# A change to a kernel

A Trainium2 kernel in raw Bass. Each change is traced through the code before it is run; then its result is given, and at the end why.

## The inputs

From the reference program:

~~~python
kernel_name = 'mk_decoder_preln_d1_seqx_r8_9c7a1d'
~~~

The reference program's inputs, by name, type and shape:

~~~text
x: float32 [4, 512, 128]
ctx_768: float32 [4, 32, 96]
L0_attn_W_q: float32 [128, 128]
L0_attn_W_dkv: float32 [128, 32]
L0_attn_W_uk: float32 [32, 128]
L0_attn_W_uv: float32 [32, 128]
L0_attn_W_o: float32 [128, 128]
L0_attn_ln_gamma: float32 [32]
L0_attn_ln_beta: float32 [32]
L0_xattn_Wq: float32 [128, 512]
L0_xattn_Wk: float32 [96, 512]
L0_xattn_Wv: float32 [96, 512]
L0_xattn_Wo: float32 [512, 128]
L0_xattn_bo: float32 [128]
L0_ffn_w_gate: float32 [352, 128]
L0_ffn_w_up: float32 [352, 128]
L0_ffn_w_down: float32 [128, 352]
~~~

## The kernel

This version passes the check below. Parts that the changes do not touch are left out, as marked.

~~~python
import concourse.bass as bass
from concourse import mybir
from contextlib import ExitStack
B, S, DM = 4, 512, 128
P = 128
NT = S // P
H, HD = 16, 8
LAT = 32
NG, GH = 4, 4
XH, XD, XK, CW = 8, 64, 32, 96
XI = XH * XD
FF = 352
BLK = 16
FFB = FF // BLK
WALL = 3 * P + 3 * P + FF
R = 4
RX = R + 1
G2 = 2
EPS = 1e-5
SCALE = float(HD) ** -0.5
# ... lines 21 to 26 stand in the diff
K_PARTS = [(0, 0, 0), (1, 1), (2,)]
MX_BANK, PV_BANK = 4, 7
ORDERS = [[(0, 0), (0, 1), (1, 0), (1, 1), (2, 0), (2, 1), (3, 0), (3, 1)],
# ... lines 30 to 32 left out
SUBS = [(b, i, half) for b in range(B) for i, half in ORDERS[b]]
# ... lines 34 to 37 left out
def before(counts):
    return [sum(counts[:n]) for n in range(len(counts) + 1)]
MAXES = before([2 * PAIRS[i] for _, i, _ in SUBS])
SCORES = before([i + 1 for _, i, _ in SUBS])
FIRST_OF = [min(u for u, (_, _, half) in enumerate(SUBS) if SUBS[u][0] == b and half == h) for b in range(B) for h in range(2)]
LAST_OF = [max(u for u, (_, _, half) in enumerate(SUBS) if SUBS[u][0] == b and half == h) for b in range(B) for h in range(2)]
ROWS = sorted((max(u for u, sub in enumerate(SUBS) if sub[:2] == (b, t)) + 1, t) for b in range(B) for t in range(NT))
# ... lines 45 to 51 stand in the diff
PAIR_AT = {0: [-105], 1: [-105, -85], 2: [-105, -90, -75, -60], 3: [-105, -85, -65, -45]}
MAX_AT = {0: [-104, -103], 1: [-104, -103, -84, -83], 2: [-104, -103, -89, -88, -74, -73, -59, -58], 3: [-104, -103, -84, -83, -64, -63, -44, -43]}
PARTS_AT = {0: [-82, -80], 1: [-62, -60], 2: [-42, -40], 3: [-22, -20]}
# ... lines 55 to 67 left out
PROJECT_AT_0 = {"stats": -40, "mv": -38, "var": -36, "rstd": -34, "xn": -20, "xnT_mm": 0, "xnT": 1, "lat_mm": 10, "lat": 11,
                "rope0": 12, "cos0": 13, "swap0": 14, "sin0": 24, "lat_stats": 20, "lat_mv": 21, "lat_var": 22,
                "lat_rstd": 23, "latn": 23, "latT_mm": 30, "latT": 31, "rope1": 40, "cos1": 42, "swap1": 44,
                "sin1": 46, "sum0": 41, "high0": 42, "rest0": 45, "mid0": 47, "low0": 50, "sum1": 49, "high1": 50,
# ... lines 72 to 88 stand in the diff
                  L0_xattn_bo, L0_ffn_w_gate, L0_ffn_w_up, L0_ffn_w_down, rope_cos, rope_sin, out0):
    f32, bf16, i32 = mybir.dt.float32, mybir.dt.bfloat16, mybir.dt.int32
    ALU, ACT, AX = mybir.AluOpType, mybir.ActivationFunctionType, mybir.AxisListType
    parts_dram = nc.dram_tensor("parts_dram", (2, 6, H * HD, S), bf16).ap()
    ctx = ExitStack()
    with ctx:
        def sb(name, shape, dt=f32):
            return ctx.enter_context(nc.sbuf_tensor(name, shape, dt))
        def pb(name, cols=512, dt=f32):
            return ctx.enter_context(nc.psum_tensor(name, [P, cols], dt))
        space = sb("space", [P, SPACE])
        used = {"early": 0, "late": 0}
        def carve(user, shape):
            size = 1
            for d in shape[1:]:
                size *= d
# ... lines 105 to 115 left out
        def late(shape):
            return carve("late", shape)
# ... lines 118 to 125 left out
        wo = sb("wo", [P, DM])
        gamma = sb("gamma", [LAT, 1])
        beta = sb("beta", [LAT, 1])
        bo = sb("bo", [P, DM])
        cos = sb("cos", [P, S])
        sin = sb("sin", [P, S])
        context = early([B * XK, CW])
        contextT = early([CW, B * XK])
        kx = early([P, 2, XI // P, B * XK])
        vx = early([P, 2, XI // P, B * XK])
        xwqT = early([P, XI // P, DM])
# ... lines 137 to 139 left out
        wraw = early([P, WALL])
        wnorm = early([P, WALL])
        wexp = early([P, WALL])
# ... lines 143 to 148 stand in the diff
        wdT = sb("wdT", [P, 3, DM])
        ident = sb("ident", [P, P])
        identb = sb("identb", [P, P], bf16)
        centre = sb("centre", [P, P])
# ... lines 153 to 156 left out
        xin = sb("xin", [P, B, NT, DM])
# ... lines 158 to 162 left out
        xn = sb("xn", [P, NT, DM])
# ... lines 164 to 172 left out
        turned = sb("turned", [P, 2, 2, S])
        roped, rest = turned[:, :, 0, :], turned[:, :, 1, :]
# ... lines 175 to 181 left out
        probs = [sb(f"probs{i}", [P, NT, HH, P]) for i in range(G2)]
        oT = sb("oT", [P, G2, 2 * P])
# ... lines 184 to 190 stand in the diff
        rstd2 = sb("rstd2", [P, R])
        xn2T = late([P, R, P])
        xmax = sb("xmax", [P, R, XH])
        xsh = late([P, R, XH, XK])
        xexp = late([P, R, XH, XK])
# ... lines 196 to 212 stand in the diff
        gated = late([P, R, FF])
        hid = late([P, R, FF])
        scaleh = sb("scaleh", [P, R, FFB])
        reciph = sb("reciph", [P, R, FFB])
        dqhT = late([P, R, 3 * P])
        outr = sb("outr", [P, NT, DM])
# ... lines 219 to 221 left out
        pvp = pb("pvp")
        misc = [pb(f"misc{i}") for i in range(2)]
# ... lines 224 to 230 stand in the diff
            parts_stored0 parts_stored1 q_half0 q_half1 k_half0 k_half1
# ... lines 232 to 239 stand in the diff
        stored = [sem(f"stored{t}") for t in range(NT)]
        def wait(eng, name, value):
            if not isinstance(value, int):
                eng.wait_ge(s[name], value)
                eng.nop(nofuse=True)
            elif value > 0:
                eng.wait_ge(s[name], value)
# ... lines 247 to 250 left out
        def blocks(ap):
            return ap.rearrange("p (a c) -> p a c", c=BLK)
        def spread(ap, n):
            return ap.unsqueeze(2).to_broadcast([P, ap.shape[1], n])
        def rope_sum(eng, ops, b, side):
            n = 2 * b + side
            wait(eng, "turned_d", n + 1)
# ... lines 258 to 285 left out
        def _(sp):
# ... lines 287 to 302 left out
            def load_stacks(b, half):
# ... lines 304 to 306 left out
                if b == 0:
                    wait(sp, "ones_ready", 2)
# ... lines 309 to 327 left out
            sp.dma_start(wdkv[:, :], L0_attn_W_dkv).then_inc(s["attn_w_loaded"], 16)
            sp.dma_start(wq_in[:, :], L0_attn_W_q).then_inc(s["attn_w_loaded"], 16)
            sp.wait_ge(s["zeros_ready"], 1)
            sp.dma_start(wuk_in[0:LAT, :], L0_attn_W_uk).then_inc(s["attn_w_loaded"], 16)
            sp.dma_start(wuv[0:LAT, :], L0_attn_W_uv).then_inc(s["attn_w_loaded"], 16)
            for dst, src in ((context[:, :], ctx_768.rearrange("b k c -> (b k) c")), (xwq[:, :], L0_xattn_Wq),
# ... lines 334 to 336 left out
                sp.dma_start(dst, src).then_inc(s["xattn_w_loaded"], 16)
            for at, src in ((0, L0_ffn_w_gate), (3 * P, L0_ffn_w_up)):
                sp.dma_start(wraw[:, at:at + 2 * P].rearrange("p (c k) -> p c k", c=2),
                             src[0:2 * P].rearrange("(c p) k -> p c k", p=P)).then_inc(s["ffn_w_loaded"], 16)
                sp.dma_start(wraw[0:FF - 2 * P, at + 2 * P:at + 3 * P], src[2 * P:FF]).then_inc(s["ffn_w_loaded"], 16)
            sp.dma_start(wraw[:, 6 * P:WALL], L0_ffn_w_down).then_inc(s["ffn_w_loaded"], 16)
# ... lines 343 to 357 left out
            for t in range(NT):
                sp.wait_ge(stored[t], 16 * B)
        @block.gpsimd
        def _(pool):
# ... lines 362 to 364 left out
            g.memset(wraw[:, :], 0.0).then_inc(s["zeros_ready"], 1)
# ... lines 366 to 368 left out
            g.memset(causal[:, :], 0.0).then_inc(s["consts_ready"], 1)
            pool.wait_ge(s["consts_ready"], 1)
# ... lines 371 to 375 left out
            g.memset(latT[:, :], 0.0).then_inc(s["consts_ready"], 1)
            pool.wait_ge(s["consts_ready"], 2)
            g.tensor_scalar(centre[:, :], ident[:, :], 1.0 / DM, None, ALU.subtract).then_inc(s["centre_ready"], 1)
            def variance(mv, var, name, sl, n):
                wait(pool, "mv" + name, n + 1)
                g.tensor_scalar(var[:, sl], mv[:, sl, 1], EPS, None, ALU.add).then_inc(s["var" + name], 1)
# ... lines 382 to 389 left out
            def max_low(u):
                pool.wait_ge(s["nhigh_d"], u + 1)
                g.tensor_tensor(nparts[:, u % G2, :, 1, :], rmax[:, u % G2, :, :], nparts[:, u % G2, :, 0, :], ALU.subtract)\
                    .then_inc(s["nlow_d"], 1)
            def round_off(norm, expo, sum_name, round_name, n):
                wait(pool, sum_name, n + 1)
                g.tensor_tensor(norm, norm, expo, ALU.subtract).then_inc(s[round_name], 1)
            def scale_back(norm, scale, dst, round_name, dq_name, n):
                wait(pool, round_name, n + 1)
                g.tensor_tensor(blocks(dst), blocks(norm), spread(scale, BLK), ALU.mult).then_inc(s[dq_name], 1)
            def row(k, step):
                r = k % R
                if step == "var2":
                    variance(mv2, var2, "2_d", slice(r, r + 1), k)
                if step == "rstd2":
                    deviation(var2, rstd2, "2_d", slice(r, r + 1), k)
                if step == "xprob":
                    wait(pool, "xrden_d", k + 1)
                    wait(pool, "xprobT_mm", k - R + 1)
# ... lines 409 to 433 stand in the diff
                if step == "var":
                    variance(mv1, var1, "1_d", slice(0, NT), b)
                if step == "rstd":
                    deviation(var1, rstd1, "1_d", slice(0, NT), b)
                if step == "lat_var":
                    variance(mvl, varl, "l_d", slice(0, NT), b)
# ... lines 440 to 445 stand in the diff
                        part_rest(pool, g, b, side)
                    if step == f"low{side}":
                        part_low(pool, g, b, side)
            def weights(step):
                if step == "bias":
                    pool.wait_ge(s["set_evac"], 8)
                    pool.wait_ge(s["xattn_w_loaded"], 16 * 6)
                    g.tensor_scalar(bo[:, :], bo[:, :], 1.0 / XH, None, ALU.mult).then_inc(s["bias_d"], 1)
                    pool.wait_ge(s["bias_d"], 1)
# ... lines 455 to 460 stand in the diff
                if step == "norm":
                    pool.wait_ge(s["w_recip"], 1)
                    g.tensor_tensor(blocks(wnorm[:, :]), blocks(wraw[:, :]), spread(wrecip[:, :], BLK), ALU.mult)\
                        .then_inc(s["w_norm"], 1)
                if step == "round":
                    round_off(wnorm[:, :], wexp[:, :], "w_sum", "w_round", 0)
                if step == "dq":
                    scale_back(wnorm[:, :], wscale[:, :], wraw[:, :], "w_round", "w_dq", 0)
# ... lines 469 to 481 left out
        def _(act):
            def copy(dst, src, scale=1.0):
                return nc.scalar.activation(dst, src, ACT.Copy, scale=scale)
            for dst, src in ((gamma[:, :], L0_attn_ln_gamma.rearrange("(p a) -> p a", a=1)),
                             (beta[:, :], L0_attn_ln_beta.rearrange("(p a) -> p a", a=1)),
                             (cos[:, :], rope_cos), (sin[:, :], rope_sin), (wo[:, :], L0_attn_W_o)):
                act.dma_start(dst, src).then_inc(s["attn_w_loaded"], 16)
            def high_part(b, side):
# ... lines 490 to 492 left out
                copy(parts[:, side, 0, :], roped[:, side, :]).then_inc(s["high_d"], 1)
            def mid_part(b, side):
                n = 2 * b + side
                wait(act, "rest_d", n + 1)
                copy(parts[:, side, 1, :], rest[:, side, :]).then_inc(s["mid_d"], 1)
            def norm_rows(src, dst, shift, rstd, done):
                for t in range(NT):
                    last = nc.scalar.activation(dst[:, t, :], src[:, t, :], ACT.Identity, bias=shift[:, t:t + 1],
                                                scale=rstd[:, t:t + 1])
                last.then_inc(s[done], 1)
            def project(b, step):
                if step == "xn" and b > 0:
                    act.wait_ge(s["shift1_d"], b)
                    act.wait_ge(s["xnT_mm"], b)
                    norm_rows(xin[:, b], xn, shift1, rstd1, "xn_d")
                if step == "latn" and b > 0:
                    act.wait_ge(s["shiftl_d"], b)
                    act.wait_ge(s["latT_mm"], b)
                    norm_rows(lat, latn, shiftl, rstdl, "latn_d")
                if step == "xnT":
                    act.wait_ge(s["xnT_mm"], b + 1)
                    copy(xnT[:, :], misc[0][:, :]).then_inc(s["xnT_d"], 1)
# ... lines 515 to 519 left out
                if step == "latT":
                    act.wait_ge(s["latT_mm"], b + 1)
                    wait(act, "v_mm", b)
                    nc.scalar.activation(latT[0:LAT, :], misc[0][0:LAT, :], ACT.Identity, bias=beta[:, :],
                                         scale=gamma[:, :]).then_inc(s["latT_d"], 1)
                for side in range(2):
                    if step == f"swap{side}":
# ... lines 527 to 529 left out
                        copy(turned[P // 2:P, side, 1, :], banks[MX_BANK][0:P // 2, :]).then_inc(s["swapped_d"], 1)
# ... lines 531 to 536 left out
            def values_in(b):
                act.wait_ge(s["v_mm"], b + 1)
                if b == 0:
                    act.wait_ge(s["va_ready"], 2)
# ... lines 541 to 543 left out
            def set_up(step):
                m = misc[0]
                act.wait_ge(s["set_mm"], step + 1)
                if step == 0:
                    copy(contextT[:, :], m[0:CW, 0:P]).then_inc(s["set_evac"], 1)
                elif step in (1, 2):
# ... lines 550 to 552 left out
                    copy(dst[XD:P, 1, :, :], src[XD:P]).then_inc(s["set_evac"], 1)
                elif step == 3:
                    copy(xwqT[:, :, :], m[:, :].rearrange("p (c k) -> p c k", c=XI // P)).then_inc(s["set_evac"], 1)
# ... lines 556 to 560 left out
                elif step in (6, 7):
                    copy(vwo[:, step - 6, :, :], m[:, :].rearrange("p (b n) -> p b n", b=B)).then_inc(s["set_evac"], 1)
                elif step in (8, 9):
                    copy(wguT[:, step - 8, :], m[:, 0:FF]).then_inc(s["set_evac"], 1)
                else:
                    copy(wdT[:, 0:2, :], m[:, 0:2 * P].rearrange("p (c n) -> p c n", c=2))
                    copy(wdT[0:FF - 2 * P, 2, :], m[0:FF - 2 * P, 2 * P:3 * P]).then_inc(s["set_evac"], 1)
# ... lines 568 to 574 left out
            def max_high(u):
                act.wait_ge(s["rmax_d"], MAXES[u + 1])
                wait(act, "nrows_mm", u - 1)
                copy(nparts[:, u % G2, :, 0, :], rmax[:, u % G2, :, :]).then_inc(s["nhigh_d"], 1)
            def max_rows(u):
                act.wait_ge(s["nrows_mm"], u + 1)
                wait(act, "nrows_placed" + str(u % 2), 32 * (u // 2))
                copy(nrows[:, u % G2, :], banks[MX_BANK + 2][0:2 * HH, 0:P // 2].bitcast(bf16)).then_inc(s["nrows_d"], 1)
            def values_out(u):
                act.wait_ge(s["pv_mm"], u + 1)
                wait(act, "oTT_mm", u - 1)
                copy(oT[:, u % G2, :], pvp[:, 0:2 * P]).then_inc(s["oT_d"], 1)
            def row(k, step):
                r = k % R
                if step == "attT":
                    act.wait_ge(s["attT_mm"], k + 1)
                    wait(act, "o_mm", k - R + 1)
# ... lines 592 to 603 stand in the diff
                        act.wait_ge(stored[k % NT], 16 * (k // NT))
# ... lines 605 to 611 stand in the diff
                    wait(act, "xprob_d", k - R + 1)
                    act.wait_ge(s["rstd2_d"], k + 1)
                    nc.scalar.activation(xexp[:, r, :, :], xsh[:, r, :, :], ACT.Exp, scale=rstd2[:, r:r + 1])\
# ... lines 615 to 626 stand in the diff
                    nc.scalar.activation(tanh[:, r, :], banks[bank_of(k, 1)][:, 0:FF], ACT.Tanh, scale=0.5)\
                        .then_inc(s["tanh_d"], 1)
                if step == "dqhT":
                    act.wait_ge(s["dqhT_mm"], k + 1)
                    wait(act, "down_mm", k - R + 1)
                    copy(dqhT[:, r, 0:2 * P], banks[bank_of(k, 1)][:, 0:2 * P])
                    copy(dqhT[0:FF - 2 * P, r, 2 * P:3 * P], banks[bank_of(k, 1)][0:FF - 2 * P, 2 * P:3 * P])\
                        .then_inc(s["dqhT_d"], 1)
            act.wait_ge(s["consts_ready"], 1)
            nc.scalar.activation(warm[:, :], halfneg[:, :], ACT.Exp)
            copy(ks[HALF + 32:P, :, :].rearrange("p c n -> p (c n)"),
                 halfneg[HALF + 32:P, 0:1].to_broadcast([32, NSTACK * HH // 2 * S]), 2.0).then_inc(s["ones_ready"], 1)
            act.wait_ge(s["attn_w_loaded"], 16 * 9)
            act.wait_ge(s["consts_ready"], 2)
            for tick in range(START, END):
                for n, i in due_slots["exp"].get(tick, ()):
# ... lines 643 to 652 left out
                if tick - 2 in SET_UP_AT:
                    if SET_UP_AT.index(tick - 2) == 1:
                        act.wait_ge(s["cross_ready"], 1)
# ... lines 656 to 660 left out
        def _(dve):
            v = nc.vector
            def row_stats(src, stats, name, tiles, n, places=None):
                for t, at in zip(tiles, places or tiles):
                    last = v.bn_stats(stats[:, t, :], src[:, at, :])
                last.then_inc(s["stats" + name], 1)
            def row_moments(stats, mv, name, tiles, n):
                wait(dve, "stats" + name, n + 1)
                for t in tiles:
                    last = v.bn_aggr(mv[:, t, :], stats[:, t, :])
                last.then_inc(s["mv" + name], 1)
            def norm_rows(src, dst, mv, rstd, name, tiles, n, done, places=None):
                wait(dve, "rstd" + name, n + 1)
                for t, at in zip(tiles, places or tiles):
                    last = v.tensor_scalar(dst[:, t, :], src[:, at, :], mv[:, t, 0:1], rstd[:, t:t + 1],
                                           ALU.subtract, ALU.mult)
                last.then_inc(s[done], 1)
            def block_max(src, scale, max_name):
                v.tensor_reduce(scale, blocks(src), axis=AX.X, op=ALU.max, apply_absolute_value=True)\
# ... lines 680 to 686 stand in the diff
            def exponent(norm, expo, norm_name, exp_name, n):
                wait(dve, norm_name, n + 1)
                v.tensor_scalar(expo.bitcast(i32), norm.bitcast(i32), 0x7F800000, None, ALU.bitwise_and)\
                    .then_inc(s[exp_name], 1)
            def rounding(expo, exp_name, clamp_name, n):
                wait(dve, exp_name, n + 1)
                v.tensor_scalar(expo, expo, 1.0, ROUND, ALU.max, ALU.mult).then_inc(s[clamp_name], 1)
# ... lines 694 to 699 stand in the diff
                wait(dve, "low_d", n - 1)
                v.tensor_tensor(turned[:, side, 0, :], banks[MX_BANK][:, :], cos[:, :], ALU.mult)\
                    .then_inc(s["cos_d"], 1)
            def turn_sin(b, side):
                n = 2 * b + side
                dve.wait_ge(s["swapped_d"], n + 1)
                v.tensor_tensor(turned[:, side, 1, :], turned[:, side, 1, :], sin[:, :], ALU.mult)\
                    .then_inc(s["turned_d"], 1)
            def project(b, step):
                if step == "stats":
                    dve.wait_ge(x_loaded[b], 16)
                    row_stats(xin[:, b], stats1, "1_d", range(NT), b)
                if step == "mv":
                    row_moments(stats1, mv1, "1_d", range(NT), b)
                if step == "xn" and b == 0:
                    norm_rows(xin[:, 0], xn, mv1, rstd1, "1_d", range(NT), 0, "xn_d")
                if step == "shift":
                    wait(dve, "rstd1_d", b + 1)
                    wait(dve, "xn_d", b)
                    v.scalar_tensor_tensor(shift1[:, :], mv1[:, :, 0], -1.0, rstd1[:, :], ALU.mult, ALU.mult)\
                        .then_inc(s["shift1_d"], 1)
                if step == "lat_stats":
                    dve.wait_ge(s["lat_d"], b + 1)
                    row_stats(lat, statsl, "l_d", range(NT), b)
                if step == "lat_mv":
                    row_moments(statsl, mvl, "l_d", range(NT), b)
                if step == "latn" and b == 0:
                    norm_rows(lat, latn, mvl, rstdl, "l_d", range(NT), 0, "latn_d")
                if step == "lat_shift":
                    wait(dve, "rstdl_d", b + 1)
                    wait(dve, "latn_d", b)
                    v.scalar_tensor_tensor(shiftl[:, :], mvl[:, :, 0], -1.0, rstdl[:, :], ALU.mult, ALU.mult)\
                        .then_inc(s["shiftl_d"], 1)
# ... lines 733 to 739 stand in the diff
                        rope_sum(dve, v, 0, side)
                    if step == f"rest{side}":
                        part_rest(dve, v, 0, side)
                    if step == f"low{side}":
                        part_low(dve, v, 0, side)
            def sorted_weights():
                for dst, src in ((wq, wq_in), (wuk, wuk_in)):
                    last = v.tensor_copy(dst[:, :].rearrange("p (d h) -> p d h", d=HD),
# ... lines 748 to 753 stand in the diff
                    dve.wait_ge(s["va_ready"], 1)
                    v.memset(va[:, :, :, HD:HD + 1], 1.0).then_inc(s["va_ready"], 1)
                if step == "sorted":
                    dve.wait_ge(s["attn_w_loaded"], 16 * 9)
                    sorted_weights()
                if step == "max":
                    dve.wait_ge(s["ffn_w_loaded"], 16 * 5)
                    block_max(wraw[:, :], wscale[:, :], "w_max")
                if step == "scale":
# ... lines 763 to 765 left out
                if step == "exp":
                    exponent(wnorm[:, :], wexp[:, :], "w_norm", "w_exp", 0)
                if step == "clamp":
                    rounding(wexp[:, :], "w_exp", "w_clamp", 0)
                if step == "sum":
                    add_rounding(wnorm[:, :], wexp[:, :], "w_clamp", "w_sum", 0)
            def max_unit(u, m):
# ... lines 773 to 778 left out
                for e in range(k):
                    c = m // 2 * k + e
                    last = v.tensor_tensor_reduce(out=summed[:, n % 2, e * w:(e + 1) * w],
                                                  in0=mxp[n % 3][:, e * w:(e + 1) * w], in1=causal[:, S - w:S],
                                                  scale=1.0, scalar=NEG, op0=ALU.add, op1=ALU.max,
                                                  accum_out=rmax[:, u % G2, m % 2, c:c + 1])
# ... lines 785 to 790 left out
            def normalise(u):
# ... lines 792 to 796 left out
                v.tensor_tensor(att[:, b % G2, i, HH * half:HH * half + HH, :].rearrange("p (h r) d -> p r h d", r=2),
                                o[:, :, :, 0:HD], total.to_broadcast([P, 2, HH // 2, HD]), ALU.mult)\
                    .then_inc(s["att_d"], 1)
            def row(k, step):
                r = k % R
# ... lines 802 to 808 stand in the diff
                    dve.wait_ge(s["sim_mm"], k + 1)
                    v.tensor_reduce(xmax[:, r, :], sim, axis=AX.X, op=ALU.max).then_inc(s["xmax_d"], 1)
                if step == "xsh":
                    dve.wait_ge(s["xmax_d"], k + 1)
                    wait(dve, "xexp_d", k - R + 1)
                    v.tensor_tensor(xsh[:, r, :, :], sim, spread(xmax[:, r, :], XK), ALU.subtract)\
                        .then_inc(s["xsh_d"], 1)
                if step == "xden":
                    dve.wait_ge(s["xexp_d"], k + 1)
                    v.tensor_reduce(xden[:, r, :], xexp[:, r, :, :], axis=AX.X, op=ALU.add).then_inc(s["xden_d"], 1)
                if step == "xrden":
# ... lines 820 to 851 stand in the diff
                    dve.wait_ge(s["up_mm"], k + 1)
                    wait(dve, "dqhT_mm", k - R + 1)
                    v.scalar_tensor_tensor(hid[:, r, :], gated[:, r, :], 0.5, banks[bank_of(k, 1)][:, 0:FF], ALU.mult,
                                           ALU.mult).then_inc(s["hid_d"], 1)
                if step == "maxh":
                    dve.wait_ge(s["hid_d"], k + 1)
                    wait(dve, "dqh_d", k - R + 1)
                    block_max(hid[:, r, :], scaleh[:, r, :], "maxh_d")
                if step == "scaleh":
# ... lines 861 to 872 stand in the diff
                    if i == 4:
                        sum_recip(n)
# ... lines 875 to 885 left out
        def _(pe):
            mm, tr = nc.tensor.matmul, nc.tensor.transpose
# ... lines 888 to 893 left out
            def project(b, step):
# ... lines 895 to 900 left out
                if step == "lat_mm":
                    pe.wait_ge(s["xnT_d"], b + 1)
                    if b == 0:
                        pe.wait_ge(s["attn_w_loaded"], 16 * 9)
# ... lines 905 to 932 left out
            def set_up(step):
                if step == 0:
                    pe.wait_ge(s["xattn_w_loaded"], 16 * 6)
                if step == 3:
                    pe.wait_ge(s["centre_ready"], 1)
# ... lines 938 to 1019 left out
            def values_turned(u):
                pe.wait_ge(s["oT_d"], u + 1)
                m = claim(PV_BANK, "att_d", u + 1)
                for r in range(2):
                    last = tr(m[:, r * P:(r + 1) * P], oT[:, u % G2, r * P:(r + 1) * P], ident[:, :])
                last.then_inc(s["oTT_mm"], 1)
            def row(k, step):
                r, b, t = k % R, k // NT, ROW_TILE[k]
                if step == "attT_mm":
                    pe.wait_ge(s["att_d"], ROW_READY[k])
                    m = claim(bank_of(k, 0), "attT_d", k + 1)
                    tr(m[:, 0:P], att[:, b % G2, t, :, :].rearrange("p h d -> p (h d)"), ident[:, :])\
                        .then_inc(s["attT_mm"], 1)
                if step == "o_mm":
                    pe.wait_ge(s["attT_d"], k + 1)
                    m = claim(bank_of(k, 0), "x1_d", k + 1)
                    mm(m[:, 0:DM], ident[:, :], xin[:, b, t, :], start=True, stop=False)
                    mm(m[:, 0:DM], attT[:, r, :], wo[:, :], start=False, stop=True).then_inc(s["o_mm"], 1)
# ... lines 1038 to 1044 stand in the diff
                    mm(m[:, 0:XH * XK], xn2T[:, r, :], wqk[:, b, :, :].rearrange("p h k -> p (h k)"),
                       start=True, stop=True).then_inc(s["sim_mm"], 1)
                if step == "xprobT_mm":
                    pe.wait_ge(s["xprob_d"], k + 1)
                    m = claim(bank_of(k, 0), "xprobT_d", k + 1)
                    for c in range(2):
                        last = tr(m[:, c * P:(c + 1) * P], xprob[:, r, c * P:(c + 1) * P], ident[:, :])
                    last.then_inc(s["xprobT_mm"], 1)
# ... lines 1053 to 1063 stand in the diff
                    pe.wait_ge(s["dqx_d"], k + 1)
                    m = claim(bank_of(k, 1), "dqxT_d", k + 1)
                    tr(m[:, 0:P], dqx[:, r, :], ident[:, :]).then_inc(s["dqxT_mm"], 1)
                if step == "gate":
                    pe.wait_ge(s["dqxT_d"], k + 1)
                    m = claim(bank_of(k, 1), "gated_d", k + 1)
                    mm(m[:, 0:FF], dqxT[:, r, :], wguT[:, 0, :], start=True, stop=True).then_inc(s["gate_mm"], 1)
                if step == "up":
                    m = claim(bank_of(k, 1), "hid_d", k + 1)
                    mm(m[:, 0:FF], dqxT[:, r, :], wguT[:, 1, :], start=True, stop=True).then_inc(s["up_mm"], 1)
                if step == "dqhT_mm":
                    pe.wait_ge(s["dqh_d"], k + 1)
                    m = claim(bank_of(k, 1), "dqhT_d", k + 1)
                    for c in range(3):
                        w = min(P, FF - c * P)
                        last = tr(m[0:w, c * P:(c + 1) * P], hid[:, k % R, c * P:c * P + w], ident[:, :])
                    last.then_inc(s["dqhT_mm"], 1)
# ... lines 1081 to 1087 stand in the diff
                                  start=False, stop=(c == 2))
                    last.then_inc(s["down_mm"], 1)
            pe.wait_ge(s["consts_ready"], 2)
# ... lines 1091 to 1119 left out
def kernel(**inputs):
# ... lines 1121 to 1126 left out
    cos, sin = rope_tables()
# ... lines 1128 to 1135 left out
~~~

## The check

Each version is built for the chip and then run in the instruction-level simulator with its race detector on. The run must end, and the outputs must be finite and agree with the reference within bounds. A version can fail by a data race, a semaphore race, a deadlock, NaN or inf, wrong values, a read of memory that it has not written, or a refusal by the build. The simulator fills memory that was never written with NaN and refuses most reads of bytes that still belong to an earlier tile.

## Change 1, to the kernel above

~~~diff
--- before.py
+++ after.py
@@ -21,6 +21,8 @@
 XSCALE = float(XD) ** -0.5
 ROUND = 1.5 * 2.0 ** 22
 BIT_DOWN = 1.0 - 2.0 ** -24
+GRID = 2.0 ** 22
+SIXTH_UP = (1.0 + 2.0 ** -23) / 6.0
 NEG = -1.0e30
 SPLIT = 6 * HD
 Q_PARTS = [(0, 3), (0, 2), (0, 1)]
@@ -45,7 +47,7 @@
 ROW_READY, ROW_TILE = [u for u, _ in ROWS], [t for _, t in ROWS]
 T = 100
 LAST = (B - 1) * NT
-SPACE = RX * P + R * (-P + 9 * P + 4 * XH * XK + 3 * FF + 3 * P)
+SPACE = RX * 3 * P + R * (6 * P + 3 * XH * XK + 3 * FF + 3 * P)
 HALF = 64
 TWO_MINUS_ONES = -(1.0 + 0xBF80 * 2.0 ** -23)
 SUB_AT = [0, 20, 40, 80, 120, 180, 240, 320, 400, 480, 540, 620, 680, 720, 740, 780, 800, 880, 940, 980, 1060, 1080, 1140, 1180, 1200, 1280, 1360, 1420, 1480, 1520, 1560, 1580]
@@ -72,17 +74,16 @@
                 "rest1": 52, "mid1": 53, "low1": 54, "store0": 55, "store1": 56, "stacks0": 57, "stacks1": 58,
                 "values": 60, "va": 61}
 ROW_AT = {"attT_mm": 20, "attT": 21, "o_mm": 40, "x1": 41, "stats2": 42, "mv2": 43, "var2": 50, "rstd2": 51, "xn2T_mm": 90, "xn2T": 91, "sim": 110, "xmax": 111, "xsh": 112, "xexp": 120, "xden": 130,
-          "xrden": 131, "xprob": 140, "xprobT_mm": 150, "xprobT": 151, "xo": 170, "x2": 171, "stats3": 172, "mv3": 173,
-          "var3": 174, "rstd3": 175, "xn3": 190, "maxx": 191, "scalex": 192, "recipx": 193, "normx": 194,
-          "expx": 200, "clampx": 201, "sumx": 202, "roundx": 203, "dqx": 204, "dqxT_mm": 230, "dqxT": 231, "gate": 240,
+          "xrden": 131, "xprob": 140, "xprobT_mm": 150, "xprobT": 151, "xo": 170, "x2": 171, "square": 171, "var3": 174, "rstd3": 175, "maxx": 191, "scalex": 192, "recipx": 193, "normx": 194, "truex": 194,
+          "expx": 200, "sumx": 202, "roundx": 203, "dqx": 204, "dqxT_mm": 230, "dqxT": 231, "gate": 240,
           "tanh": 241, "gated": 250, "up": 260, "hid": 261, "maxh": 262, "scaleh": 263, "reciph": 264, "normh": 270,
-          "exph": 280, "clamph": 281, "sumh": 282, "roundh": 290, "dqh": 291, "dqhT_mm": 310, "dqhT": 311, "down": 320,
+          "exph": 280, "sumh": 282, "roundh": 290, "dqh": 291, "dqhT_mm": 310, "dqhT": 311, "down": 320,
           "outr": 321, "out": 322}
 ROW_AT_END = dict(ROW_AT)
 ROW_FIRST = [66, 146, 266, 426, 646, 706, 806, 831, 1086, 1166, 1206, 1231, 1386, 1506, 1586, 1626]
 SET_UP_AT = [-328, -318, -308, -298, -288, -278, -268, -258, -228, -218, -208]
 WEIGHT_AT = {"va0": -415, "va1": -414, "sorted": -413, "clear": -400, "max": -340, "scale": -338, "recip": -336, "norm": -334,
-             "exp": -300, "clamp": -298, "sum": -296, "round": -280, "dq": -278, "bias": -218}
+             "exp": -300, "clamp": -298, "sum": -296, "round": -280, "dq": -278, "bias": -218, "centred": -216, "vwosum": -217}
 START, END = -T * (NG + 1), T * (4 * B + 6)
 def decoder_layer(nc, x, ctx_768, L0_attn_W_q, L0_attn_W_dkv, L0_attn_W_uk, L0_attn_W_uv, L0_attn_W_o,
                   L0_attn_ln_gamma, L0_attn_ln_beta, L0_xattn_Wq, L0_xattn_Wk, L0_xattn_Wv, L0_xattn_Wo,
@@ -143,6 +144,8 @@
         xwo = early([P, XI // P, DM])
         wqk = sb("wqk", [P, B, XH, XK])
         vwo = sb("vwo", [P, 2, B, DM])
+        vwoc = sb("vwoc", [P, 2, B, DM])
+        vwosum = sb("vwosum", [P, 2 * B])
         wscale = sb("wscale", [P, WALL // BLK])
         wrecip = sb("wrecip", [P, WALL // BLK])
         wguT = sb("wguT", [P, 2, FF])
@@ -184,7 +187,7 @@
         rsum = sb("rsum", [P, G2, HH])
         att = sb("att", [P, G2, NT, H, HD])
         attT = late([P, R, P])
-        x1 = late([P, R, DM])
+        x1 = late([P, RX, DM])
         stats2 = sb("stats2", [P, R, 6])
         mv2 = sb("mv2", [P, R, 2])
         var2 = sb("var2", [P, R])
@@ -196,17 +199,18 @@
         xden = sb("xden", [P, R, XH])
         xrden = sb("xrden", [P, R, XH])
         xprob = late([P, R, XH * XK])
-        xprobT = late([P, R, 2 * P])
-        x2 = late([P, RX, DM])
-        stats3 = sb("stats3", [P, R, 6])
-        mv3 = sb("mv3", [P, R, 2])
+        xprobT = late([P, RX, 2 * P])
+        mv3 = sb("mv3", [P, R])
         var3 = sb("var3", [P, R])
         rstd3 = sb("rstd3", [P, R])
-        xn3 = late([P, R, DM])
+        x2c = late([P, R, DM])
+        squares = sb("squares", [P, DM], bf16)
         scalex = sb("scalex", [P, R, DM // BLK])
         recipx = sb("recipx", [P, R, DM // BLK])
+        truex = sb("truex", [P, R, DM // BLK])
         normx = late([P, R, DM])
-        expx = late([P, R, DM])
+        expx = sb("expx", [P, R, DM], bf16)
+        exph = sb("exph", [P, R, FF], bf16)
         dqx = late([P, R, DM])
         dqxT = late([P, R, P])
         tanh = late([P, R, FF])
@@ -224,7 +228,7 @@
         banks = misc + stp + mxp + [pvp]
         def bank_of(k, side):
             return side if k < B * NT - 2 else MX_BANK + k % 2
-        names = """bias_d shift1_d shiftl_d centre_ready va_ready consts_ready ones_ready cross_ready zeros_ready attn_w_loaded ffn_w_loaded xattn_w_loaded
+        names = """vwosum_d centred_d truex_d bias_d shift1_d shiftl_d centre_ready va_ready consts_ready ones_ready cross_ready zeros_ready attn_w_loaded ffn_w_loaded xattn_w_loaded
             w_sorted w_max w_scale w_recip w_norm w_clamp w_exp w_sum w_round w_dq w_tr w_evac
             set_mm set_evac stats1_d mv1_d var1_d rstd1_d xn_d xnT_mm xnT_d lat_mm lat_d statsl_d mvl_d varl_d
             rstdl_d latn_d latT_mm latT_d rope_mm cos_d swapped_d turned_d roped_d high_d rest_d mid_d low_d v_mm va_d
@@ -232,8 +236,8 @@
             mx_mm rmax_d nhigh_d nlow_d nrows_mm nrows_d nrows_placed0 nrows_placed1 st_mm probs_d masked_d pv_mm oT_d
             oTT_mm rsum_d att_d attT_mm attT_d o_mm x1_d stats2_d mv2_d var2_d rstd2_d xn2T_mm xn2T_d
             sim_mm xmax_d xsh_d xexp_d xden_d xrden_d xprob_d xprobT_mm xprobT_d xo_mm x2_d
-            stats3_d mv3_d var3_d rstd3_d xn3_d maxx_d scalex_d recipx_d normx_d clampx_d expx_d sumx_d roundx_d dqx_d
-            dqxT_mm dqxT_d gate_mm tanh_d gated_d up_mm hid_d maxh_d scaleh_d reciph_d normh_d clamph_d exph_d
+            mv3_d var3_d rstd3_d maxx_d scalex_d recipx_d normx_d expx_d sumx_d roundx_d dqx_d
+            dqxT_mm dqxT_d gate_mm tanh_d gated_d up_mm hid_d maxh_d scaleh_d reciph_d normh_d exph_d
             sumh_d roundh_d dqh_d dqhT_mm dqhT_d down_mm outr_d""".split()
         s = {n: sem(n) for n in names}
         x_loaded = [sem(f"x_loaded{b}") for b in range(B)]
@@ -409,25 +413,29 @@
                     g.tensor_tensor(xprob[:, r, :].rearrange("p (h k) -> p h k", k=XK), xexp[:, r, :, :],
                                     spread(xrden[:, r, :], XK), ALU.mult).then_inc(s["xprob_d"], 1)
                 if step == "var3":
-                    variance(mv3, var3, "3_d", slice(r, r + 1), k)
+                    wait(pool, "mv3_d", k + 1)
+                    g.tensor_scalar(var3[:, r:r + 1], mv3[:, r:r + 1], 1.0 / DM, EPS, ALU.mult, ALU.add)\
+                        .then_inc(s["var3_d"], 1)
                 if step == "rstd3":
                     deviation(var3, rstd3, "3_d", slice(r, r + 1), k)
                 if step == "normx":
                     wait(pool, "recipx_d", k + 1)
                     wait(pool, "dqx_d", k - R + 1)
-                    g.tensor_tensor(blocks(normx[:, r, :]), blocks(xn3[:, r, :]), spread(recipx[:, r, :], BLK),
+                    g.tensor_tensor(blocks(normx[:, r, :]), blocks(x2c[:, r, :]), spread(recipx[:, r, :], BLK),
                                     ALU.mult).then_inc(s["normx_d"], 1)
-                if step == "roundx":
-                    round_off(normx[:, r, :], expx[:, r, :], "sumx_d", "roundx_d", k)
                 if step == "dqx":
+                    wait(pool, "truex_d", k + 1)
                     wait(pool, "dqxT_mm", k - R + 1)
-                    scale_back(normx[:, r, :], scalex[:, r, :], dqx[:, r, :], "roundx_d", "dqx_d", k)
+                    scale_back(normx[:, r, :], truex[:, r, :], dqx[:, r, :], "roundx_d", "dqx_d", k)
+                if step == "truex":
+                    wait(pool, "scalex_d", k + 1)
+                    wait(pool, "rstd3_d", k + 1)
+                    g.tensor_tensor(truex[:, r, :], scalex[:, r, :], rstd3[:, r:r + 1].to_broadcast([P, DM // BLK]), ALU.mult)\
+                        .then_inc(s["truex_d"], 1)
                 if step == "normh":
                     wait(pool, "reciph_d", k + 1)
                     g.tensor_tensor(blocks(tanh[:, r, :]), blocks(hid[:, r, :]), spread(reciph[:, r, :], BLK),
                                     ALU.mult).then_inc(s["normh_d"], 1)
-                if step == "roundh":
-                    round_off(tanh[:, r, :], gated[:, r, :], "sumh_d", "roundh_d", k)
                 if step == "dqh":
                     scale_back(tanh[:, r, :], scaleh[:, r, :], hid[:, r, :], "roundh_d", "dqh_d", k)
             def project(b, step):
@@ -440,6 +448,10 @@
                 if step == "lat_rstd":
                     deviation(varl, rstdl, "l_d", slice(0, NT), b)
                 for side in range(2 if b else 0):
+                    if step == f"sin{side}" and b > 0:
+                        pool.wait_ge(s["swapped_d"], 2 * b + side + 1)
+                        g.tensor_tensor(turned[:, side, 1, :], turned[:, side, 1, :], sin[:, :], ALU.mult)\
+                            .then_inc(s["turned_d"], 1)
                     if step == f"sum{side}":
                         rope_sum(pool, g, b, side)
                     if step == f"rest{side}":
@@ -455,6 +467,14 @@
                     products = vwo[:, :, :, :].rearrange("p c b n -> p (c b) n")
                     g.tensor_tensor(products, products, bo[:, :].unsqueeze(1).to_broadcast([P, 2 * B, DM]), ALU.add)\
                         .then_inc(s["bias_d"], 1)
+                if step == "centred":
+                    pool.wait_ge(s["bias_d"], 2)
+                    products = vwo[:, :, :, :].rearrange("p c b n -> p (c b) n")
+                    pool.wait_ge(s["vwosum_d"], 1)
+                    g.tensor_scalar(vwosum[:, :], vwosum[:, :], 1.0 / DM, None, ALU.mult).then_inc(s["centred_d"], 1)
+                    pool.wait_ge(s["centred_d"], 1)
+                    g.tensor_tensor(vwoc[:, :, :, :].rearrange("p c b n -> p (c b) n"), products,
+                                    spread(vwosum[:, :], DM), ALU.subtract).then_inc(s["centred_d"], 1)
                 if step == "clear":
                     g.memset(kx[:, :, :, :], 0.0)
                     g.memset(vx[:, :, :, :], 0.0).then_inc(s["cross_ready"], 1)
@@ -592,12 +612,17 @@
                     copy(attT[:, r, :], banks[bank_of(k, 0)][:, 0:P]).then_inc(s["attT_d"], 1)
                 if step == "x1":
                     act.wait_ge(s["o_mm"], k + 1)
-                    wait(act, "xo_mm", k - R + 1)
-                    copy(x1[:, r, :], banks[bank_of(k, 0)][:, 0:DM]).then_inc(s["x1_d"], 1)
+                    wait(act, "down_mm", k - RX + 1)
+                    copy(x1[:, k % RX, :], banks[bank_of(k, 0)][:, 0:DM]).then_inc(s["x1_d"], 1)
                 if step == "x2":
                     act.wait_ge(s["xo_mm"], k + 1)
-                    wait(act, "down_mm", k - RX + 1)
-                    copy(x2[:, k % RX, :], banks[bank_of(k, 0)][:, 0:DM]).then_inc(s["x2_d"], 1)
+                    wait(act, "normx_d", k - R + 1)
+                    copy(x2c[:, r, :], banks[bank_of(k, 0)][:, 0:DM]).then_inc(s["x2_d"], 1)
+                if step == "square":
+                    act.wait_ge(s["x2_d"], k + 1)
+                    wait(act, "var3_d", k - R + 1)
+                    nc.scalar.activation(squares[:, :], x2c[:, r, :], ACT.Square, accum_out=mv3[:, r:r + 1])\
+                        .then_inc(s["mv3_d"], 1)
                 if step == "outr":
                     act.wait_ge(s["down_mm"], k + 1)
                     if k >= NT:
@@ -605,7 +630,7 @@
                     copy(outr[:, k % NT, :], banks[bank_of(k, 1)][:, 0:DM]).then_inc(s["outr_d"], 1)
                 if step == "xn2T":
                     act.wait_ge(s["xn2T_mm"], k + 1)
-                    wait(act, "sim_mm", k - R + 1)
+                    wait(act, "xo_mm", k - R + 1)
                     copy(xn2T[:, r, :], banks[bank_of(k, 0)][:, 0:P]).then_inc(s["xn2T_d"], 1)
                 if step == "xexp":
                     act.wait_ge(s["xsh_d"], k + 1)
@@ -615,12 +640,20 @@
                         .then_inc(s["xexp_d"], 1)
                 if step == "xprobT":
                     act.wait_ge(s["xprobT_mm"], k + 1)
-                    wait(act, "xo_mm", k - R + 1)
-                    copy(xprobT[:, r, :], banks[bank_of(k, 0)][:, 0:2 * P]).then_inc(s["xprobT_d"], 1)
+                    wait(act, "down_mm", k - RX + 1)
+                    copy(xprobT[:, k % RX, :], banks[bank_of(k, 0)][:, 0:2 * P]).then_inc(s["xprobT_d"], 1)
                 if step == "dqxT":
                     act.wait_ge(s["dqxT_mm"], k + 1)
                     wait(act, "up_mm", k - R + 1)
                     copy(dqxT[:, r, :], banks[bank_of(k, 1)][:, 0:P]).then_inc(s["dqxT_d"], 1)
+                if step == "expx":
+                    act.wait_ge(s["normx_d"], k + 1)
+                    wait(act, "roundx_d", k - R + 1)
+                    nc.scalar.activation(expx[:, r, :], normx[:, r, :], ACT.Abs, scale=GRID).then_inc(s["expx_d"], 1)
+                if step == "exph":
+                    act.wait_ge(s["normh_d"], k + 1)
+                    wait(act, "roundh_d", k - R + 1)
+                    nc.scalar.activation(exph[:, r, :], tanh[:, r, :], ACT.Abs, scale=GRID).then_inc(s["exph_d"], 1)
                 if step == "tanh":
                     act.wait_ge(s["gate_mm"], k + 1)
                     wait(act, "dqh_d", k - R + 1)
@@ -680,7 +713,7 @@
                     .then_inc(s[max_name], 1)
             def block_scale(scale, max_name, scale_name, n):
                 wait(dve, max_name, n + 1)
-                v.tensor_scalar(scale, scale, 1.0 / 6.0, 1e-12, ALU.mult, ALU.max).then_inc(s[scale_name], 1)
+                v.tensor_scalar(scale, scale, SIXTH_UP, 1e-12, ALU.mult, ALU.max).then_inc(s[scale_name], 1)
             def block_recip(scale, recip, scale_name, recip_name, n):
                 wait(dve, scale_name, n + 1)
                 v.reciprocal(recip, scale).then_inc(s[recip_name], 1)
@@ -694,6 +727,9 @@
             def add_rounding(norm, expo, clamp_name, sum_name, n):
                 wait(dve, clamp_name, n + 1)
                 v.scalar_tensor_tensor(norm, norm, BIT_DOWN, expo, ALU.mult, ALU.add).then_inc(s[sum_name], 1)
+            def to_grid(norm, size, size_name, done, n):
+                wait(dve, size_name, n + 1)
+                v.scalar_tensor_tensor(norm, size, ROUND, norm, ALU.max, ALU.subtract).then_inc(s[done], 1)
             def turn_cos(b, side):
                 n = 2 * b + side
                 dve.wait_ge(s["rope_mm"], n + 1)
@@ -733,7 +769,7 @@
                 for side in range(2):
                     if step == f"cos{side}":
                         turn_cos(b, side)
-                    if step == f"sin{side}":
+                    if step == f"sin{side}" and b == 0:
                         turn_sin(b, side)
                 for side in range(0 if b else 2):
                     if step == f"sum{side}":
@@ -748,6 +784,10 @@
                                          src[:, :].rearrange("p (h d) -> p d h", d=HD))
                 last.then_inc(s["w_sorted"], 1)
             def weights(step):
+                if step == "vwosum":
+                    dve.wait_ge(s["bias_d"], 2)
+                    v.tensor_reduce(vwosum[:, :], vwo[:, :, :, :].rearrange("p c b n -> p (c b) n"), axis=AX.X, op=ALU.add)\
+                        .then_inc(s["vwosum_d"], 1)
                 if step == "va0":
                     v.memset(va[:, :, :, :], 0.0).then_inc(s["va_ready"], 1)
                 if step == "va1":
@@ -802,7 +842,7 @@
                 sim = banks[bank_of(k, 0)][:, 0:XH * XK].rearrange("p (h k) -> p h k", k=XK)
                 if step == "stats2":
                     dve.wait_ge(s["x1_d"], k + 1)
-                    row_stats(x1, stats2, "2_d", [r], k)
+                    row_stats(x1, stats2, "2_d", [r], k, [k % RX])
                 if step == "mv2":
                     row_moments(stats2, mv2, "2_d", [r], k)
                 if step == "xmax":
@@ -820,32 +860,20 @@
                     dve.wait_ge(s["xden_d"], k + 1)
                     wait(dve, "xprob_d", k - R + 1)
                     v.reciprocal(xrden[:, r, :], xden[:, r, :]).then_inc(s["xrden_d"], 1)
-                if step == "stats3":
-                    dve.wait_ge(s["x2_d"], k + 1)
-                    row_stats(x2, stats3, "3_d", [r], k, [k % RX])
-                if step == "mv3":
-                    row_moments(stats3, mv3, "3_d", [r], k)
-                if step == "xn3":
-                    wait(dve, "normx_d", k - R + 1)
-                    norm_rows(x2, xn3, mv3, rstd3, "3_d", [r], k, "xn3_d", [k % RX])
                 if step == "maxx":
-                    wait(dve, "xn3_d", k + 1)
+                    wait(dve, "x2_d", k + 1)
                     wait(dve, "dqx_d", k - R + 1)
-                    block_max(xn3[:, r, :], scalex[:, r, :], "maxx_d")
+                    block_max(x2c[:, r, :], scalex[:, r, :], "maxx_d")
                 if step == "scalex":
                     block_scale(scalex[:, r, :], "maxx_d", "scalex_d", k)
                 if step == "recipx":
                     block_recip(scalex[:, r, :], recipx[:, r, :], "scalex_d", "recipx_d", k)
-                if step == "expx":
-                    wait(dve, "roundx_d", k - R + 1)
-                    exponent(normx[:, r, :], expx[:, r, :], "normx_d", "expx_d", k)
-                if step == "clampx":
-                    rounding(expx[:, r, :], "expx_d", "clampx_d", k)
                 if step == "sumx":
-                    add_rounding(normx[:, r, :], expx[:, r, :], "clampx_d", "sumx_d", k)
+                    to_grid(normx[:, r, :], expx[:, r, :], "expx_d", "sumx_d", k)
+                if step == "roundx":
+                    to_grid(normx[:, r, :], expx[:, r, :], "sumx_d", "roundx_d", k)
                 if step == "gated":
                     dve.wait_ge(s["tanh_d"], k + 1)
-                    wait(dve, "roundh_d", k - R + 1)
                     v.scalar_tensor_tensor(gated[:, r, :], tanh[:, r, :], 1.0, banks[bank_of(k, 1)][:, 0:FF], ALU.add,
                                            ALU.mult).then_inc(s["gated_d"], 1)
                 if step == "hid":
@@ -861,12 +889,10 @@
                     block_scale(scaleh[:, r, :], "maxh_d", "scaleh_d", k)
                 if step == "reciph":
                     block_recip(scaleh[:, r, :], reciph[:, r, :], "scaleh_d", "reciph_d", k)
-                if step == "exph":
-                    exponent(tanh[:, r, :], gated[:, r, :], "normh_d", "exph_d", k)
-                if step == "clamph":
-                    rounding(gated[:, r, :], "exph_d", "clamph_d", k)
                 if step == "sumh":
-                    add_rounding(tanh[:, r, :], gated[:, r, :], "clamph_d", "sumh_d", k)
+                    to_grid(tanh[:, r, :], exph[:, r, :], "exph_d", "sumh_d", k)
+                if step == "roundh":
+                    to_grid(tanh[:, r, :], exph[:, r, :], "sumh_d", "roundh_d", k)
             v.memset(ks[32:HALF, :, :].rearrange("p c n -> p (c n)").bitcast(f32), TWO_MINUS_ONES)                .then_inc(s["ones_ready"], 1)
             for tick in range(START, END):
                 for n, i in due_slots["value"].get(tick, ()):
@@ -1038,7 +1064,7 @@
                 if step == "xn2T_mm":
                     pe.wait_ge(s["x1_d"], k + 1)
                     m = claim(bank_of(k, 0), "xn2T_d", k + 1)
-                    tr(m[:, 0:P], x1[:, r, :], ident[:, :]).then_inc(s["xn2T_mm"], 1)
+                    tr(m[:, 0:P], x1[:, k % RX, :], ident[:, :]).then_inc(s["xn2T_mm"], 1)
                 if step == "sim":
                     pe.wait_ge(s["xn2T_d"], k + 1)
                     m = claim(bank_of(k, 0), "xsh_d", k + 1)
@@ -1053,11 +1079,11 @@
                 if step == "xo":
                     pe.wait_ge(s["xprobT_d"], k + 1)
                     if k == 0:
-                        pe.wait_ge(s["bias_d"], 2)
+                        pe.wait_ge(s["centred_d"], 2)
                     m = claim(bank_of(k, 0), "x2_d", k + 1)
-                    mm(m[:, 0:DM], ident[:, :], x1[:, r, :], start=True, stop=False)
+                    mm(m[:, 0:DM], xn2T[:, r, :], centre[:, :], start=True, stop=False)
                     for c in range(2):
-                        last = mm(m[:, 0:DM], xprobT[:, r, c * P:(c + 1) * P], vwo[:, c, b, :],
+                        last = mm(m[:, 0:DM], xprobT[:, k % RX, c * P:(c + 1) * P], vwoc[:, c, b, :],
                                   start=False, stop=(c == 1))
                     last.then_inc(s["xo_mm"], 1)
                 if step == "dqxT_mm":
@@ -1081,7 +1107,9 @@
                 if step == "down":
                     pe.wait_ge(s["dqhT_d"], k + 1)
                     m = claim(bank_of(k, 1), "outr_d", k + 1)
-                    mm(m[:, 0:DM], ident[:, :], x2[:, k % RX, :], start=True, stop=False)
+                    mm(m[:, 0:DM], ident[:, :], x1[:, k % RX, :], start=True, stop=False)
+                    for c in range(2):
+                        mm(m[:, 0:DM], xprobT[:, k % RX, c * P:(c + 1) * P], vwo[:, c, b, :], start=False, stop=False)
                     for c in range(3):
                         w = min(P, FF - c * P)
                         last = mm(m[:, 0:DM], dqhT[0:w, k % R, c * P:(c + 1) * P], wdT[0:w, c, :],
~~~

### Trace

1. Hunks in order.
- Constants: `GRID`, `SIXTH_UP`.
- `SPACE` is re-formed.
- Step tables drop stats3, mv3, xn3, clampx and clamph; add `square`, `truex`, `centred`, `vwosum`.
- New SBUF: `vwoc`, `vwosum`, `squares`, `truex`, `x2c`, and bf16 `expx`, `exph`. `x1` and `xprobT` become RX deep; `mv3` becomes [P, R].
- Semaphore names follow.
- Pool: new var3, normx source, `truex`, dqx scale, the sin product for b > 0, and `centred`. roundx and roundh leave it.
- ACT: x1, x2, `square`, xn2T, xprobT, `expx`, `exph`.
- DVE: `SIXTH_UP`, `to_grid`, `vwosum`, stats2 index, roundx and roundh arrive; one gated wait goes.
- PE: xn2T source, xo from `xn2T`/`centre`/`vwoc`, down from `x1`, `xprobT` and `vwo`.

2. Space. Late buffers at RX: x1 128 + xprobT 256 = 3P. At R: attT, xn2T, x2c, normx, dqx, dqxT = 6P; xsh, xexp, xprob = 3·256; tanh, gated, hid = 3·352; dqhT = 3P. This matches `SPACE`: 1920 + 4·2976 = 13824 floats, where it was 14592. Do the early buffers still fit? Printed ones sum to 96+128+1024+1024+512+512+3360 = 6656, leaving 7168 for the unprinted ones. New SBUF outside is 4096+32+256+1024+2816+128 bytes, less 3072 and about 112: roughly 5.0 KiB net. The whole SBUF total cannot be formed from the printed lines.

3. Aliasing of early and late. The first late write is attT of row 0, tick 87. Early data ends in the set-up steps; ACT waits `set_mm` up to 11 before then, and the last PE set-up reads follow `w_dq`. The new Pool and DVE work reads `vwo`, which has its own storage. Moved offsets change nothing.

4. `vwosum`/`vwoc`. Pool bias waits `set_evac` 8 and ends at `bias_d` 2. DVE waits `bias_d` 2 and reduces [P, 8, 128] to [P, 8]. Pool waits `vwosum_d` 1, scales, waits its own `centred_d` 1, subtracts and reaches 2. Could DVE at -217 block something that bias needs? `set_evac` 8 comes from ACT step 7, scheduled near -256, and the DVE weight work is earlier. No cycle. PE at k = 0 waits `centred_d` 2, which also covers the biased `vwo` that down reads.

5. xo arithmetic. `mm(m, xn2T[:, r, :], centre)` is x1 times (I − 1/DM). The remaining term uses rows with their mean removed. The sum is x2 minus its mean. PE waited `centre_ready` in set-up step 3 and `xn2T_d` in sim. down rebuilds x2 as x1 + probs·vwo, start only on the first matmul, stop only at c == 2 of the last loop; `b` is defined in PE's row.

6. Reuse of `x1` and `xprobT`. Row 5 writes slot 0 after `down_mm` 1; row 15 writes slot 0 after `down_mm` 11, i.e. down of row 10. Both last readers are on PE. DVE's stats2 read of x1 precedes rstd2, xexp, xprob, xo and so down. Schedule: row 12 x1 is at 1427 and down of row 7 at 1151; row 11 at 1272 against 1126; row 15 at 1667 against 1526. No backwards wait. xn2T now waits `xo_mm` k-3: row 12 at 1477 against xo of row 8 at 1256.

7. `x2c`. ACT waits `normx_d` k-R+1. For k = 4 that is 1: Pool has read row 0, and DVE's max lies before recipx, before normx. ACT's own square of row 0 is earlier on a strict FIFO, and square of row 3 waited `x2_d` 4. `square` follows x2 in the table at the same tick 171, and waits `x2_d`. `squares` is one buffer, rewritten only by ACT; square k+1 waits the x2 copy k+1, issued after square k. `mv3[r]` waits `var3_d` k-3. Square with an accumulator output is the sum of fp32 results per the Trainium skill's "ScalarE activation tables"; var3 then divides by DM.

8. Is `rstd3` overwritten under truex? deviation(k) on Pool waits `var3_d` k+1, which var3(k) raises, and var3(k) is queued after truex(k-4). `truex[r]` is rewritten after `scalex_d` k+1, and maxx waited `dqx_d` k-3. `scalex` is read by truex before dqx, so that same wait covers it. The [P, 1] to [P, 8] broadcast is legal.

9. The grid. For |norm| below 1.5 the constant is 1.5·2^22, ulp 0.5. From 2 to 4 the size is 2^23 to 2^24, ulp 1; from 4 to 6 ulp 2. Does bf16 coarseness spoil a binade edge? 1.997 may give 2^23: C − 1.997 still rounds to a distance of 2, and +1.997 also gives 2. At 4.01, C = 2^24, the result is 4 both ways. bf16 sizes are multiples of 2^15, so every size sits on the grid. The second `to_grid` gives C − (C − q) = q, sign restored, with the same `size`. Ties such as 3.5 go to even rather than down, but `SIXTH_UP` lowers norm by about one part in 2^23, replacing `BIT_DOWN`; differences are single rare elements.

10. Lifetimes there. `expx` waits `normx_d` and `roundx_d` k-3; sumx waits `expx_d`, roundx waits `sumx_d`, dqx waits `roundx_d`. The same holds for exph. The dropped `roundh_d` wait in gated protected Pool's read of gated; gated now feeds only hid on DVE, and DVE has waited `hid_d` k-3 in maxh of row k-4 before it. Increments of roundx_d and roundh_d come from one engine. Mixed bf16 and fp32 SBUF inputs are ordinary DVE operands.

11. sin on Pool for b > 0. `turned_d` counts 1 and 2 come from DVE, 3 to 8 from Pool. Can 3 land before 2? Pool waits `swapped_d` 3; ACT's swap for batch 1 follows `mid_part(0, 1)`, which waits `rest_d` 2, itself behind rope_sum's wait on `turned_d` 2. Ordered. `sin` was loaded before ACT's wait of 16·9, which precedes the swap.

12. What did DVE's `turned_d` also prove? That DVE's cos product in `turned[:, side, 0]` was done, which Pool's rope_sum reads. Now the proof must come through ACT's swap or an explicit wait. The lines after the `turned_d` wait and the lines opening the swap step are left out. The swap reads `banks[MX_BANK]`, as turn_cos does, and the Trainium skill's "PSUM" says two engines reading one bank and quadrant collide, so the passing code needs an order between them; for batch 0, `PROJECT_AT_0` puts cos (13, 42) before swap (14, 44). If that order is cos first, `swapped_d` carries it. This is strongly suggested, not printed.

13. Weighing. No certain fault appears. The riskiest access is Pool's read of the cos half, covered by `pool.wait_ge(s["swapped_d"], 2 * b + side + 1)` if the swap follows cos; a data race there is the main alternative, with SBUF size and rounding flips behind it. The forecast is a pass.

Verdict before the run: it passes the check (chance of passing: 77 in 100).

### Result

The version passed the check.

## Why change 1 passed

A near version deadlocked:

~~~text
DeadlockException: Deadlock detected!
simulate(): machine quiescent with 5 timeline(s) still parked — deadlock:
  Core 0: DVE waits for PL, PL waits for DVE.
  Core 0: DVE is stuck at I-3012 (EventSemaphore, just before kernel.py:767): rstdl_d (Sem141) is 3 and must be >= 4. PL I-611 (TensorTensor, kernel.py:388) would add 1, but comes 5 instructions after I-602, where PL is stuck.
  Core 0: PL is stuck at I-602 (EventSemaphore, just before kernel.py:433): scalex_d (Sem203) is 5 and must be >= 6. DVE I-3026 (TensorScalarPtr, kernel.py:716) would add 1, but comes 11 instructions after I-3012, where DVE is stuck; 10 more instructions would add to it.
[cut]
~~~

From that version to this one:

~~~diff
--- before.py
+++ after.py
@@ -75,5 +75,5 @@
                 "values": 60, "va": 61}
 ROW_AT = {"attT_mm": 20, "attT": 21, "o_mm": 40, "x1": 41, "stats2": 42, "mv2": 43, "var2": 50, "rstd2": 51, "xn2T_mm": 90, "xn2T": 91, "sim": 110, "xmax": 111, "xsh": 112, "xexp": 120, "xden": 130,
-          "xrden": 131, "xprob": 140, "xprobT_mm": 150, "xprobT": 151, "xo": 170, "x2": 171, "square": 171, "var3": 174, "rstd3": 175, "truex": 175, "maxx": 191, "scalex": 192, "recipx": 193, "normx": 194,
+          "xrden": 131, "xprob": 140, "xprobT_mm": 150, "xprobT": 151, "xo": 170, "x2": 171, "square": 171, "var3": 174, "rstd3": 175, "maxx": 191, "scalex": 192, "recipx": 193, "normx": 194, "truex": 194,
           "expx": 200, "sumx": 202, "roundx": 203, "dqx": 204, "dqxT_mm": 230, "dqxT": 231, "gate": 240,
           "tanh": 241, "gated": 250, "up": 260, "hid": 261, "maxh": 262, "scaleh": 263, "reciph": 264, "normh": 270,
~~~

The easiest place to break is `truex` on Pool. It waits `wait(pool, "scalex_d", k + 1)`, which DVE raises in `block_scale` at row tick 192. Both queues run in order, and Pool also serves DVE's projection work. What keeps it right is the table entry `"normx": 194, "truex": 194`: Pool meets this wait only in the part of its queue that already needs DVE's scale chain, since `normx` waits `recipx_d`.

The near version differs only in `"truex": 175`. Its message shows Pool stuck on `scalex_d` 5, needing 6: `truex` of row 5. With `ROW_FIRST` 706, and if ticks are base plus offset, that wait fell at 881 and `scalex` at 898; now it falls at 900. DVE stood on `rstdl_d` 3, needing 4, which fits `wait(dve, "rstdl_d", b + 1)` for b = 3 (likely `lat_shift`). Pool's increment came 5 instructions behind its stuck wait, and DVE's `scalex_d` increment 11 behind its own. Each waited on work queued behind the other's wait.

The deciding rule, from the code and the message: an in-order queue must not wait for another engine's later step when that engine first needs something queued behind the wait.

The trace in hindsight. The forecast was right. The pass was reached without the decisive check: step 8 tested only whether `rstd3`, `truex` and `scalex` are overwritten and whether the broadcast is legal, never whether Pool's new `scalex_d` wait at 194 stands after DVE's `scalex` at 192. Steps 4 and 6 looked for backwards waits only for `vwosum`, `x1`, `xprobT` and `xn2T`. Recounted: 13824 floats, 8352 new bytes less 3184 gives 5168, and ticks 1427 against 1151 hold. Steps 11 and 12 rested on the left-out ACT order and swap lines; step 3's tick 87 assumes an unprinted base rule. The result settles the SBUF total and, for the simulator, the cos-half race and the rounding values; on a chip these last two are not run.

To carry over. When a step added to an in-order engine waits on another engine, compare its tick with the producer's and list what either queue holds between them, including the other pipeline's work that the producer's engine waits for.
